# A change to a kernel

A Trainium2 kernel in raw Bass. Each change is traced through the code before it is run; then its result is given, and at the end why.

## The inputs

The reference program's inputs, by name, type and shape:

~~~text
L0_attn_x: float32 [4, 512, 256]
L0_attn_B: float32 [128, 256]
L0_attn_C: float32 [256, 128]
L0_attn_D: float32 [256]
L0_ffn_gate_w: float32 [8, 256]
L0_ffn_w1: float32 [8, 512, 256]
L0_ffn_w2: float32 [8, 256, 512]
L0_ffn_w3: float32 [8, 512, 256]
L0_c: float32 [4, 256]
L0_wmod: float32 [256, 1536]
~~~

## The kernel

This version passes the check below. Parts that the changes do not touch are left out, as marked.

~~~python
from contextlib import ExitStack
import concourse.bass as bass
from concourse import mybir
P = 128
BATCH, SEQ, D, NSTATE = 4, 512, 256, 128
E, I, TOPK = 8, 512, 2
TOKENS = BATCH * SEQ
TILES = TOKENS // P
PB = SEQ // P
KD = D // P
KI = I // P
W3 = KD * I
W2 = 2 * W3
WSTEP = W2 + KI * D
MROW = 3 * D
EPS = 1e-5
JITTER2 = 0.02
FAR = -3.0e38
FIRST_TILES = 1
LATER_TILES = 3
FIRST_CAP = FIRST_TILES * P
STATIC = E * (FIRST_TILES + LATER_TILES)
LATER = E * LATER_TILES
EXTRA = 4
EXTRA_MAX = (TOPK * TOKENS - TOPK * FIRST_CAP) // P - TOPK * LATER_TILES
COLS = LATER + EXTRA_MAX
HROW = 2 * D + E
RING = 9
YRING = 6
# ... lines 30 to 34 left out
ALU = mybir.AluOpType
ACT = mybir.ActivationFunctionType
AX_X = mybir.AxisListType.X
C_ID = 0
C_UP = C_ID + P
C_IOTA = C_UP + P
C_TOK = C_IOTA + P
C_TIE = C_TOK + 2 * TILES
C_TRASH = C_TIE + E
C_BEFORE = C_TRASH + 1
C_END = C_BEFORE + E * E
class Unit:
    def __init__(self, number, expert, tiles, blocks, first_step):
        self.number, self.expert, self.tiles, self.blocks = number, expert, tiles, blocks
        self.width = len(tiles) * P
        self.steps = range(first_step, first_step + KI // blocks)
def units():
    made, tile, step = [], 0, 0
    for count, blocks in ((FIRST_TILES, KI), (LATER_TILES, 1)):
        for e in range(E):
            made.append(Unit(len(made), e, range(tile, tile + count), blocks, step))
            tile += count
            step += KI // blocks
    return made
def build(nc, x_in, bT_in, c_in, dT_in, gw_in, w_in, cond_in, wmod_in, const_in, out):
    ctx = ExitStack()
    with ctx:
        def sb(name, cols, dt=F32):
            return ctx.enter_context(nc.sbuf_tensor(name, [P, cols], dt))
        def sem(name):
            return ctx.enter_context(nc.semaphore(name))
        h2_dram = nc.dram_tensor("h2_gb_comb_rows", (TOKENS, HROW), F32, kind="Internal").ap()
        mod_dram = nc.dram_tensor("mod_rows", (BATCH, 3 * D), F32, kind="Internal").ap()
# ... lines 68 to 77 left out
        WC = KD * BATCH
# ... lines 79 to 106 left out
        R = PB * E
        TE = TILES * E
        NP = TOPK * TILES
        NB = TOPK * PB
# ... lines 111 to 156 left out
        extra_off = sb("extra_off", EXTRA_MAX, I32)
        extra_gate = sb("extra_gate", EXTRA_MAX, I32)
        extra_used = sb("extra_used", 1, I32)
        warm_in = sb("warm_in", 512, BF16)
        SLOTS = E + COLS
        empty = sb("empty", SLOTS)
        token1 = sb("token1", SLOTS)
        row_from = sb("row_from", SLOTS, U32)
        row_to = sb("row_to", SLOTS, U32)
        plan = units()
        ROWS_LOW = 5
        assert ROWS_LOW * HROW <= 2 * KD * MROW and (RING - ROWS_LOW) * HROW <= BATCH * MROW
        rows = [wmod[:, n * HROW:(n + 1) * HROW] for n in range(ROWS_LOW)] + \
            [mod_all[:, n * HROW:(n + 1) * HROW] for n in range(RING - ROWS_LOW)]
        WIDE = LATER_TILES * P
        rowsT = [work[:, 0:KD * WIDE], hT[:, 0:KD * WIDE]]
        silu = [stateT[:, 0:I], first_hot[:, :].bitcast(F32)[:, 0:I]]
        actT_first = [work[:, KD * P:KD * P + I], hT[:, KD * P:KD * P + I]]
        actT_later = [x[:, 0:KI * WIDE], x[:, KI * WIDE:2 * KI * WIDE]]
        y_gated = [xhat2[0][:, n * D:(n + 1) * D] for n in range(PB)] + \
            [xhat2[1][:, I + n * D:I + (n + 1) * D] for n in range(YRING - PB)]
        act_ = xhat2[1][:, 0:I]
        assert KD * P + I <= KD * WIDE and 2 * KI * WIDE <= TILES * D
        def actT(unit):
            return (actT_first if unit.number < E else actT_later)[unit.number % 2]
        ident = const[:, C_ID:C_ID + P]
        iota = const[:, C_IOTA:C_IOTA + P]
        bank = [ctx.enter_context(nc.psum_tensor(f"bank{n}", [P, 512], F32)) for n in range(8)]
# ... lines 185 to 199 left out
        up1_ps = [bank[0], bank[3]]
        up3_ps = [bank[1], bank[4]]
        rowsT_ps = [bank[2], bank[7]]
        y_ps = [bank[5], bank[6]]
        actT_ps = bank[7]
# ... lines 205 to 269 left out
        table_ready = sem("extra_tile_tables_ready")
        rows_loaded = [sem(f"rows_gathered{n}") for n in range(RING)]
        rowsT_ps_ready = sem("rowsT_psum_ready")
        rowsT_ready = sem("rowsT_ready")
        up1_ready = sem("up1_psum_ready")
        up3_ready = sem("up3_psum_ready")
        silu_ready = sem("silu_ready")
        act_ready = sem("act_ready")
        actT_ps_ready = sem("actT_psum_ready")
        actT_ready = sem("actT_ready")
        y_ready = sem("y_psum_ready")
        y_gated_ready = sem("y_gated_ready")
        y_added = [sem(f"y_added_to_output{n}") for n in range(YRING)]
        block = ctx.enter_context(nc.Block())
        STEPS = plan[-1].steps[-1] + 1
        UNITS = len(plan)
        ALL = STATIC + EXTRA_MAX
        ALWAYS = STATIC + EXTRA
        def extra_tiles_used(engine):
            return engine.value_load(extra_used[0:1, 0:1], min_val=0, max_val=EXTRA_MAX)
        def extra_step(s):
            return STEPS + s - STATIC
        def extra_unit(s):
            return UNITS + s - STATIC
        def slot_column(s):
            if s < E or s >= STATIC:
                return s
            e, q = divmod(s - E, LATER_TILES)
            return E + q * E + e
        @block.sync
        def _(sp):
            def x_rows(ap, b, n):
                return ap[b * SEQ:(b + n) * SEQ, :].rearrange("(j p) d -> p j d", p=P)
            def tiles(t, b, n):
                return t[:, b * PB * D:(b + n) * PB * D].rearrange("p (j d) -> p j d", d=D)
            def load_expert(e):
                cut = e * WSTEP + W2
                for c0, c1 in ((e * WSTEP, cut), (cut, (e + 1) * WSTEP)):
                    sp.dma_start(w[:, c0:c1], w_in[:, c0:c1]).then_inc(w_loaded[e], 16)
            def store_x1(b):
                sp.wait_ge(x1_ready, 2 * b + 2)
                sp.dma_start(x_rows(out, b, 1), tiles(x, b, 1)).then_inc(x1_stored, 16)
            def store_h2(b):
                sp.wait_ge(h2_ready, b + 1)
                sp.dma_start(h2_dram[b * SEQ:(b + 1) * SEQ, 0:D].rearrange("(j p) d -> p j d", p=P),
                             tiles(h2, b % 2, 1)).then_inc(h2_stored[b], 16)
            def store_combine(b):
                sp.wait_ge(combine_ready, b + 1)
                sp.dma_start(h2_dram[b * SEQ:(b + 1) * SEQ, 2 * D:HROW].rearrange("(j p) e -> p j e", p=P),
                             combine[:, b * R:(b + 1) * R].rearrange("p (j e) -> p j e", e=E))\
                    .then_inc(comb_stored[b], 16)
            half = KD * MROW
            sp.dma_start(cond[:, :], cond_in).then_inc(cond_loaded, 16)
            sp.dma_start(tiles(x, 0, 1), x_rows(x_in, 0, 1)).then_inc(x_first_loaded, 16)
            sp.dma_start(wmod[:, 0:half], wmod_in[:, 0:half]).then_inc(wmod_a_loaded, 16)
            sp.dma_start(const[:, :], const_in).then_inc(const_loaded, 16)
# ... lines 326 to 362 left out
        def _(pool):
# ... lines 364 to 367 left out
            def power1(b):
                pool.wait_ge(var_ready, b + 1)
                pool.tensor_tensor(rstd[:, :], var_eps[:, :], minus_half[:, :], ALU.pow).then_inc(rstd_ready, 1)
            def power2(b):
                pool.wait_ge(var2_ready, b + 1)
                if b:
                    pool.wait_ge(xhat2_ready, PB * b)
                pool.tensor_tensor(rstd2[:, :], var_eps2[:, :], minus_half[:, :], ALU.pow).then_inc(rstd2_ready, 1)
                pool.wait_ge(rstd2_ready, b + 1)
                pool.tensor_tensor(shift2[:, :], minus_mean2[:, :], rstd2[:, :], ALU.mult).then_inc(shift2_ready, 1)
            def row(b, m):
                return mod_all[:, b * MROW + m * D:b * MROW + (m + 1) * D].unsqueeze(1).to_broadcast((P, PB, D))
            def h2_tiles(b):
                return h2[:, (b % 2) * PB * D:(b % 2 + 1) * PB * D].rearrange("p (j d) -> p j d", d=D)
            def scale_h2(b):
                pool.wait_ge(xhat2_ready, PB * (b + 1))
                if b >= 2:
                    pool.wait_ge(h2_stored[b - 2], 16)
                pool.tensor_tensor(h2_tiles(b), xhat2[b % 2].rearrange("p (j d) -> p j d", d=D), row(b, 1), ALU.mult)\
                    .then_inc(h2_scaled, 1)
            def shift_h2(b):
                pool.wait_ge(h2_scaled, b + 1)
                pool.tensor_tensor(h2_tiles(b), h2_tiles(b), row(b, 0), ALU.add).then_inc(h2_ready, 1)
            def fetch(s):
                h = s % RING
                if s >= RING:
                    pool.wait_ge(y_gated_ready, s - RING + 1)
                c = slot_column(s)
                source = h2_dram[0:SEQ, :] if s < E else h2_dram
                pool.indirect_dma_start(rows[h], None, source,
                                        bass.IndirectOffsetOnAxis(ap=row_from[:, c:c + 1], axis=0))\
                    .then_inc(rows_loaded[h], 16)
            def landed(s):
                if s >= 0:
                    pool.wait_ge(y_added[s % YRING], 16 * (s // YRING + 1))
            def add_back(s):
                pool.wait_ge(y_gated_ready, s + 1)
                c = slot_column(s)
                pool.indirect_dma_start(out, bass.IndirectOffsetOnAxis(ap=row_to[:, c:c + 1], axis=0),
                                        y_gated[s % YRING], None, compute_op=ALU.add)\
                    .then_inc(y_added[s % YRING], 16)
# ... lines 409 to 424 left out
            pool.wait_ge(h2_stored[0], 16)
            pool.wait_ge(gb_stored, 16 * BATCH)
            pool.wait_ge(comb_stored[0], 16)
            fetch(0)
            fetch(1)
            power2(3)
            scale_h2(2)
            fetch(2)
            shift_h2(2)
            fetch(3)
            scale_h2(3)
            shift_h2(3)
            pool.wait_ge(h2_ready, BATCH)
            for s in range(4, E):
                fetch(s)
            pool.wait_ge(x1_stored, 16 * BATCH)
            for u in plan:
                if u.number == E - 2:
                    pool.wait_ge(from_ready, 1)
                    for b in range(1, BATCH):
                        pool.wait_ge(h2_stored[b], 16)
                        pool.wait_ge(comb_stored[b], 16)
                if u.number >= E - 2 and u.number + 2 < UNITS:
                    for s in plan[u.number + 2].tiles:
                        fetch(s)
                if u.number == UNITS - 1:
                    for s in range(STATIC, ALWAYS):
                        fetch(s)
                if u.number:
                    for s in plan[u.number - 1].tiles:
                        landed(s)
                for s in u.tiles:
                    add_back(s)
            for s in plan[-1].tiles:
                landed(s)
            for s in range(STATIC, ALWAYS):
                if s > STATIC:
                    landed(s - 1)
                add_back(s)
            pool.wait_ge(table_ready, 1)
            used = extra_tiles_used(pool)
            with pool.If(used > EXTRA):
                fetch(ALWAYS)
                for s in range(ALWAYS, ALL):
                    if s + 1 < ALL:
                        fetch(s + 1)
                    landed(s - 1)
                    add_back(s)
                landed(ALL - 1)
            landed(ALWAYS - 1)
        @block.scalar
        def _(act):
            act.wait_ge(cond_loaded, 16)
            act.activation(cond_silu[:, :], cond[:, :], ACT.Silu).then_inc(cond_done, 1)
            def modulate(b):
                for k in range(KD):
                    act.wait_ge(xhatT_ready, KD * b + k + 1)
                    act.activation(hT[:, k * SEQ:(k + 1) * SEQ], xhatT_ps[k][:, :], ACT.Identity,
                                   bias=mod_col[:, k * BATCH + b:k * BATCH + b + 1],
                                   scale=mod_col[:, WC + k * BATCH + b:WC + k * BATCH + b + 1]).then_inc(hT_ready, 1)
            def state(b):
                act.wait_ge(state_ps_ready, b + 1)
                act.activation(stateT[:, :], state_ps[:, :], ACT.Tanh).then_inc(state_ready, 1)
# ... lines 488 to 503 left out
            def exponentials(b):
                act.wait_ge(below_ready, b + 1)
                act.activation(expo[:, :], below[:, :], ACT.Exp, scale=-1.0).then_inc(expo_ready, 1)
# ... lines 507 to 510 left out
            def diagonals(b):
                for k in range(KD):
                    last = act.activation(diag[:, b * D + k * P:b * D + (k + 1) * P], ident, ACT.Copy,
                                          scale=ga_d[:, k * BATCH + b:k * BATCH + b + 1])
                last.then_inc(diag_ready, 1)
            def copy_c_ga(n):
                act.wait_ge(c_ga_ps_ready, n + 1)
                act.activation(c_ga[:, n * 512:(n + 1) * 512], c_ga_ps[n][:, :], ACT.Copy).then_inc(c_ga_ready, 1)
# ... lines 519 to 526 left out
            for b in range(BATCH):
# ... lines 528 to 537 left out
                normalize2(b)
            def copy_rowsT(u):
                act.wait_ge(rowsT_ps_ready, u.number + 1)
                if len(u.tiles) == 1:
                    act.activation(rowsT[u.number % 2][:, 0:KD * P], rowsT_ps[0][:, 0:KD * P], ACT.Copy)\
                        .then_inc(rowsT_ready, 1)
                else:
                    act.activation(rowsT[u.number % 2][:, 0:u.width], rowsT_ps[0][:, 0:u.width], ACT.Copy)
                    act.activation(rowsT[u.number % 2][:, u.width:2 * u.width], rowsT_ps[1][:, 0:u.width], ACT.Copy)\
                        .then_inc(rowsT_ready, 1)
            def silu_step(st, width):
                act.wait_ge(up1_ready, st + 1)
                if st >= 2:
                    act.wait_ge(act_ready, st - 1)
                act.activation(silu[st % 2][:, 0:width], up1_ps[st % 2][:, 0:width], ACT.Silu).then_inc(silu_ready, 1)
            exponentials(1)
            copy_rowsT(plan[0])
# ... lines 555 to 560 left out
                        copy_rowsT(plan[u.number + 1])
                if u.number == 1:
                    exponentials(BATCH - 1)
            def copy_extra_rowsT(s):
                act.wait_ge(rowsT_ps_ready, extra_unit(s) + 1)
                act.activation(rowsT[s % 2][:, 0:KD * P], rowsT_ps[0][:, 0:KD * P], ACT.Copy).then_inc(rowsT_ready, 1)
            def extra(s, more):
                silu_step(extra_step(s), I)
                if more:
                    copy_extra_rowsT(s + 1)
                act.wait_ge(actT_ps_ready, s - STATIC + 1)
                act.activation(actT_first[0], actT_ps[:, :], ACT.Copy).then_inc(actT_ready, 1)
            copy_extra_rowsT(STATIC)
            for s in range(STATIC, ALWAYS):
                extra(s, s + 1 < ALWAYS)
            used = extra_tiles_used(act)
            with act.If(used > EXTRA):
                copy_extra_rowsT(ALWAYS)
                for s in range(ALWAYS, ALL):
                    extra(s, s + 1 < ALL)
        @block.tensor
        def _(pe):
            def transpose_xhat(b):
                pe.wait_ge(xhat_ready, b + 1)
                for k in range(KD):
                    for q in range(PB):
                        last = pe.transpose(xhatT_ps[k][:, q * P:(q + 1) * P],
                                            xhat[:, q * D + k * P:q * D + (k + 1) * P], ident)
                    last.then_inc(xhatT_ready, 1)
            def mod_rows(ps, half):
                for n, (col0, width) in enumerate(((0, 512), (512, 256))):
                    for k in range(KD):
                        c0 = (half * KD + k) * MROW + col0
                        last = pe.matmul(ps[n][0:BATCH, 0:width], cond_silu[:, k * BATCH:(k + 1) * BATCH],
                                         wmod[:, c0:c0 + width], start=(k == 0), stop=(k == KD - 1))
                return last
            def mod_columns(ps, ms):
                for n, m in enumerate(ms):
                    for c in range(KD):
                        last = pe.matmul(ps[:, n * WC + c * BATCH:n * WC + (c + 1) * BATCH],
                                         mod_row[0:BATCH, m * D + c * P:m * D + (c + 1) * P], ident[0:BATCH, 0:BATCH],
                                         start=True, stop=True)
                return last
            def keep_warm(n):
                for _ in range(n):
                    pe.matmul(warm_ps[:, :], warm_in[:, 0:P], warm_in[:, :], start=True, stop=True)
            def state_in(b):
                for k in range(KD):
                    pe.wait_ge(hT_ready, KD * b + k + 1)
                    last = pe.matmul(state_ps[:, :], bT[:, k * NSTATE:(k + 1) * NSTATE], hT[:, k * SEQ:(k + 1) * SEQ],
                                     start=(k == 0), stop=(k == KD - 1))
                last.then_inc(state_ps_ready, 1)
# ... lines 613 to 626 left out
            def transpose_xhat2(b):
                for q in range(PB):
                    pe.wait_ge(xhat2_ready, PB * b + q + 1)
                    for k in range(KD):
                        last = pe.transpose(h2T_ps[k][:, q * P:(q + 1) * P],
                                            xhat2[b % 2][:, q * D + k * P:q * D + (k + 1) * P], ident)
                last.then_inc(h2T_ps_ready, 1)
# ... lines 634 to 643 left out
            def totals(ps, tiles):
                for j in range(tiles):
                    pe.matmul(ps, ones_b[:, :], both[:, j * E:(j + 1) * E], start=(j == 0), stop=(j == tiles - 1))
# ... lines 647 to 654 left out
            def first_table():
                pe.wait_ge(first_hot_ready, 1)
                for n in range(NB):
                    last = pe.matmul(first_tab_ps, first_hot[:, n * P:(n + 1) * P], pick[:, n * E:(n + 1) * E],
                                     start=(n == 0), stop=(n == NB - 1))
                last.then_inc(first_tab_ready, 1)
# ... lines 661 to 671 left out
            def transpose_c(n):
                pe.wait_ge(hT_ready, n + 1)
                pe.wait_ge(c_scaled_ready, n + 1)
                for i in range(4):
                    last = pe.transpose(c_ga_ps[n][:, i * P:(i + 1) * P], c_scaled[:, (4 * n + i) * P:(4 * n + i + 1) * P],
                                        ident)
                last.then_inc(c_ga_ps_ready, 1)
# ... lines 679 to 708 left out
            def transpose_rows(u):
                if u.number >= 1:
                    pe.wait_ge(rowsT_ready, u.number)
                if u.number == E:
                    pe.wait_ge(from_ready, 1)
                for t, s in enumerate(u.tiles):
                    pe.wait_ge(rows_loaded[s % RING], 16 * (s // RING + 1))
                    for k in range(KD):
                        if len(u.tiles) == 1:
                            to = rowsT_ps[0][:, k * P:(k + 1) * P]
                        else:
                            to = rowsT_ps[k][:, t * P:(t + 1) * P]
                        last = pe.transpose(to, rows[s % RING][:, k * P:(k + 1) * P], ident)
                last.then_inc(rowsT_ps_ready, 1)
            def up(u, st, m):
                ps, done = (up3_ps, up3_ready) if m else (up1_ps, up1_ready)
                free = act_ready if m else silu_ready
                if st >= 2:
                    pe.wait_ge(free, st - 1)
                first = (st - u.steps[0]) * u.blocks
                for n in range(u.blocks):
                    for k in range(KD):
                        c0 = u.expert * WSTEP + m + k * I + (first + n) * P
                        last = pe.matmul(ps[st % 2][:, n * u.width:(n + 1) * u.width], w[:, c0:c0 + P],
                                         rowsT[u.number % 2][:, k * u.width:(k + 1) * u.width],
                                         start=(k == 0), stop=(k == KD - 1))
                last.then_inc(done, 1)
            def down(u):
                pe.wait_ge(act_ready, u.steps[-1] + 1)
                for t, s in enumerate(u.tiles):
                    if s >= 2:
                        pe.wait_ge(y_gated_ready, s - 1)
                    for k in range(KI):
                        c0 = u.expert * WSTEP + W2 + k * D
                        last = pe.matmul(y_ps[s % 2][:, 0:D], actT(u)[:, k * u.width + t * P:k * u.width + (t + 1) * P],
                                         w[:, c0:c0 + D], start=(k == 0), stop=(k == KI - 1))
                    last.then_inc(y_ready, 1)
            def later_ranks():
                pe.wait_ge(both_ready, BATCH)
# ... lines 748 to 760 left out
                    last = pe.matmul(tab_ps, lo_hot[:, n * P:(n + 1) * P], col_hot[:, n * COLS:(n + 1) * COLS],
                                     start=(n == 0), stop=(n == NP - 1))
                last.then_inc(tab_ready, 1)
            transpose_rows(plan[0])
            transpose_xhat2(BATCH - 1)
            for u in plan:
                pe.wait_ge(rowsT_ready, u.number + 1)
                if u.number == 0:
                    pe.wait_ge(first_from_ready, 1)
                if u.number < E:
                    pe.wait_ge(w_loaded[u.expert], 32)
                if u.number == 1:
                    pe.wait_ge(x1_ready, 2 * BATCH)
                up(u, u.steps[0], 0)
                if len(u.steps) > 1:
                    up(u, u.steps[0], W3)
                if u.number == 0:
# ... lines 778 to 789 left out
                for st in u.steps[1:]:
                    up(u, st, 0)
                    up(u, st, W3)
            def transpose_extra_rows(s):
                pe.wait_ge(rowsT_ready, extra_unit(s))
                pe.wait_ge(rows_loaded[s % RING], 16 * (s // RING + 1))
                for k in range(KD):
                    last = pe.transpose(rowsT_ps[0][:, k * P:(k + 1) * P], rows[s % RING][:, k * P:(k + 1) * P], ident)
                last.then_inc(rowsT_ps_ready, 1)
            def weight_column(s):
                return pe.value_load(extra_off[0:1, s - STATIC:s - STATIC + 1], min_val=0, max_val=(E - 1) * WSTEP)
            def extra_up(s, off):
                st = extra_step(s)
                pe.wait_ge(rowsT_ready, extra_unit(s) + 1)
                for m, ps, done, free in ((0, up1_ps, up1_ready, silu_ready), (W3, up3_ps, up3_ready, act_ready)):
                    pe.wait_ge(free, st - 1)
                    for k in range(KD):
                        last = pe.matmul(ps[st % 2][:, :], rowsT[s % 2][:, k * P:(k + 1) * P],
                                         w[:, bass.ds(off + m + k * I, I)], start=(k == 0), stop=(k == KD - 1))
                    last.then_inc(done, 1)
            def transpose_act(s):
                pe.wait_ge(act_ready, extra_step(s) + 1)
                for k in range(KI):
                    last = pe.transpose(actT_ps[:, k * P:(k + 1) * P], act_[:, k * P:(k + 1) * P], ident)
                last.then_inc(actT_ps_ready, 1)
            def extra_down(s, off):
                pe.wait_ge(actT_ready, s - STATIC + 1)
                pe.wait_ge(y_gated_ready, s - 1)
                for k in range(KI):
                    last = pe.matmul(y_ps[s % 2][:, 0:D], actT_first[0][:, k * P:(k + 1) * P],
                                     w[:, bass.ds(off + W2 + k * D, D)], start=(k == 0), stop=(k == KI - 1))
                last.then_inc(y_ready, 1)
            def extra_tiles(first, end):
                off = weight_column(first)
                for s in range(first, end):
                    extra_up(s, off)
                    if s > first:
                        extra_down(s - 1, before)
                    if s + 1 < end:
                        transpose_extra_rows(s + 1)
                    transpose_act(s)
                    before = off
                    if s + 1 < end:
                        off = weight_column(s + 1)
                extra_down(end - 1, before)
            pe.wait_ge(table_ready, 1)
            transpose_extra_rows(STATIC)
            down(plan[-1])
            extra_tiles(STATIC, ALWAYS)
            used = extra_tiles_used(pe)
            with pe.If(used > EXTRA):
                transpose_extra_rows(ALWAYS)
                extra_tiles(ALWAYS, ALL)
        @block.vector
        def _(dve):
            steps = [0]
            def link(ins):
                ins.then_inc(dve_done, 1)
                steps[0] += 1
                dve.wait_ge(dve_done, steps[0])
            def x_tile(b, q):
                return x[:, (b * PB + q) * D:(b * PB + q + 1) * D]
            def moments(st, mv):
                for q in range(PB):
                    last = dve.bn_aggr(mv[:, q * 2:(q + 1) * 2], st[:, q * 6:(q + 1) * 6])
                link(last)
            def statistics(b):
                for q in range(PB):
                    last = dve.bn_stats(stats[:, q * 6:(q + 1) * 6], x_tile(b, q))
                link(last)
                moments(stats, mean_var)
                dve.tensor_scalar(var_eps[:, :], mean_var[:, 1:2 * PB:2], EPS, None, ALU.add).then_inc(var_ready, 1)
            def normalize(b):
                dve.wait_ge(rstd_ready, b + 1)
# ... lines 864 to 886 left out
            def clamp_gate(out_, in_, t_sign, t_abs):
                dve.tensor_scalar(t_sign, in_, 0.0, 2.0, ALU.is_ge, ALU.mult)
                link(dve.scalar_tensor_tensor(t_abs, in_, -1.0, in_, ALU.mult, ALU.max))
                link(dve.tensor_scalar(t_abs, t_abs, 0.25, None, ALU.max))
                return dve.scalar_tensor_tensor(out_, t_sign, -1.0, t_abs, ALU.add, ALU.mult)
            def score(b, c):
                return logit[:, (b * TOPK + c) * R:(b * TOPK + c + 1) * R]
            def by_choice(ap):
                return ap.rearrange("p (c r) -> p c r", c=TOPK)
            def by_expert(ap):
                return ap.rearrange("p (n e) -> p n e", e=E)
            def best_of(t, b):
                return t[:, b * R:(b + 1) * R].rearrange("p (q e) -> p e q", e=E)[:, 0:TOPK, :]
# ... lines 900 to 952 left out
            def rows_of(c0, c1, ps, from_done, to_done):
                dve.tensor_scalar(row_from[:, c0:c1], ps, -1.0, 0.0, ALU.add, ALU.max)
                link(dve.tensor_copy(token1[:, c0:c1], ps))
                link(dve.tensor_scalar(empty[:, c0:c1], token1[:, c0:c1], 0.0, const[:, C_TRASH:C_TRASH + 1],
                                       ALU.is_equal, ALU.mult))
                dve.scalar_tensor_tensor(row_to[:, c0:c1], token1[:, c0:c1], -1.0, empty[:, c0:c1], ALU.add, ALU.add)\
                    .then_inc(from_done, 1)
            def first_rows():
                dve.wait_ge(first_tab_ready, 1)
                rows_of(0, E, first_tab_ps, first_from_ready, first_from_ready)
# ... lines 963 to 1005 left out
            def slot_hots(b):
                for n in range(b * NB, (b + 1) * NB):
                    j = b * PB + n % PB
                    last = dve.tensor_scalar(lo_hot[:, n * P:(n + 1) * P], iota_h[:, :], lo_f[:, n:n + 1],
                                             const[:, C_TOK + j:C_TOK + j + 1], ALU.is_equal, ALU.mult)
                last.then_inc(lo_hot_ready, 1)
            def later_rows():
                dve.wait_ge(tab_ready, 1)
                rows_of(E, SLOTS, tab_ps, from_ready, from_ready)
            def extra_tables():
                link(dve.tensor_scalar(extra_end[:, :], extra_first[:, :], 1.0 / P, None, ALU.mult))
                link(dve.tensor_tensor(extra_end[:, :], extra_end[:, :], extra_of[:, :], ALU.add))
                link(dve.tensor_tensor(by_expert(past[0:1, :]),
                                       iota[0:1, 0:EXTRA_MAX].unsqueeze(2).to_broadcast((1, EXTRA_MAX, E)),
                                       extra_end[0:1, :].unsqueeze(1).to_broadcast((1, EXTRA_MAX, E)), ALU.is_ge))
                link(dve.tensor_reduce(extra_expert[0:1, :], by_expert(past[0:1, :]), AX_X, ALU.add))
                link(dve.tensor_scalar(extra_expert[0:1, :], extra_expert[0:1, :], float(E - 1), None, ALU.min))
                dve.tensor_copy(extra_used[0:1, :], extra_end[0:1, E - 1:E])
                dve.tensor_scalar(extra_off[0:1, :], extra_expert[0:1, :], float(WSTEP), None, ALU.mult)
                dve.tensor_scalar(extra_gate[0:1, :], extra_expert[0:1, :], float(2 * D), None, ALU.add)\
                    .then_inc(table_ready, 1)
            def act_step(st, width, to, last_reader):
                dve.wait_ge(silu_ready, st + 1)
                dve.wait_ge(up3_ready, st + 1)
                if last_reader:
                    dve.wait_ge(y_ready, last_reader)
                dve.tensor_tensor(to, silu[st % 2][:, 0:width], up3_ps[st % 2][:, 0:width], ALU.mult).then_inc(act_ready, 1)
            def gate_y(s, gate_col):
                dve.wait_ge(y_ready, s + 1)
                if s >= YRING:
                    dve.wait_ge(y_added[s % YRING], 16 * (s // YRING))
                r = rows[s % RING]
                dve.scalar_tensor_tensor(y_gated[s % YRING], y_ps[s % 2][:, 0:D], gate_col, r[:, D:2 * D],
                                         ALU.mult, ALU.mult).then_inc(y_gated_ready, 1)
            def gate_unit(u):
                for s in u.tiles:
                    gate_y(s, rows[s % RING][:, 2 * D + u.expert:2 * D + u.expert + 1])
# ... lines 1043 to 1102 left out
            def first_unit(u, between=None):
                if u.number:
                    gate_unit(plan[u.number - 1])
                if between:
                    between()
                act_step(u.steps[0], u.width * u.blocks, actT(u)[:, 0:I], max(u.number - 1, 0))
# ... lines 1109 to 1128 left out
            extra_tables()
            first_unit(plan[7])
            dve.wait_ge(x1_stored, 16 * BATCH)
            for u in plan[E:]:
                for st in u.steps:
                    c0 = (st - u.steps[0]) * u.width
                    act_step(st, u.width, actT(u)[:, c0:c0 + u.width], u.tiles[0] - LATER_TILES if u.number >= E + 2 else 0)
                    if st == u.steps[0]:
                        gate_unit(plan[u.number - 1])
            def extra(first, end):
                for s in range(first, end):
                    dve.wait_ge(actT_ps_ready, s - STATIC)
                    act_step(extra_step(s), I, act_, 0)
                    if s > first:
                        gate_extra(s - 1)
                gate_extra(end - 1)
            def gate_extra(s):
                n = s - STATIC
                at = dve.value_load(extra_gate[0:1, n:n + 1], min_val=2 * D, max_val=HROW - 1)
                gate_y(s, rows[s % RING][:, bass.ds(at, 1)])
            gate_unit(plan[-1])
            extra(STATIC, ALWAYS)
            used = extra_tiles_used(dve)
            with dve.If(used > EXTRA):
                extra(ALWAYS, ALL)
def kernel(**inputs):
    import numpy as np
    import concourse.bacc as bacc
    from concourse.bass_utils import run_bass_kernel_spmd
    def rows_by_chunk(a):
        c = a.shape[0] // P
        return np.ascontiguousarray(a.reshape(c, P, -1).transpose(1, 0, 2).reshape(P, -1))
    def experts(a):
        t = a.transpose(0, 2, 1)
        e, n, m = t.shape
        return t.reshape(e, n // P, P, m).transpose(2, 0, 1, 3).reshape(P, e, -1)
    arr = {k: np.asarray(v) for k, v in inputs.items()}
    const = np.zeros((P, C_END), np.float32)
    const[:, C_ID:C_ID + P] = np.eye(P)
    const[:, C_UP:C_UP + P] = np.triu(np.ones((P, P)), 1)
    const[:, C_IOTA:C_IOTA + P] = np.arange(P)
    const[:, C_TOK:C_TOK + 2 * TILES] = 1 + np.arange(P)[:, None] + P * np.tile(np.arange(TILES), 2)
    const[:, C_TIE:C_TIE + E] = E - np.arange(E)
    const[:, C_BEFORE:C_BEFORE + E * E] = P * np.tril(np.ones((E, E)), -1).reshape(1, -1)
    const[:, C_TRASH] = TOKENS + 1 + np.arange(P)
    feeds = {
        "x_in": np.ascontiguousarray(arr["L0_attn_x"].reshape(TOKENS, D)),
        "bT_in": rows_by_chunk(arr["L0_attn_B"].T),
        "c_in": rows_by_chunk(arr["L0_attn_C"]),
        "dT_in": rows_by_chunk(arr["L0_attn_D"].reshape(D, 1)),
        "gw_in": rows_by_chunk(arr["L0_ffn_gate_w"].T),
        "w_in": np.concatenate([experts(arr["L0_ffn_" + n]) for n in ("w1", "w3", "w2")], axis=2).reshape(P, -1),
        "cond_in": rows_by_chunk(arr["L0_c"].T),
        "wmod_in": np.concatenate([rows_by_chunk(arr["L0_wmod"][:, h * MROW:(h + 1) * MROW]) for h in range(2)], axis=1),
        "const_in": const,
    }
    nc = bacc.Bacc("TRN2", target_bir_lowering=False, num_devices=1)
    aps = [nc.dram_tensor(n, a.shape, F32, kind="ExternalInput").ap() for n, a in feeds.items()]
    out = nc.dram_tensor("out", (TOKENS + P, D), F32, kind="ExternalOutput").ap()
    build(nc, *aps, out)
    r = run_bass_kernel_spmd(nc, [feeds], core_ids=[0])
    return r.results[0]["out"][:TOKENS].reshape(BATCH, SEQ, D)
~~~

## The check

Each version is built for the chip and then run in the instruction-level simulator with its race detector on. The run must end, and the outputs must be finite and agree with the reference within bounds. A version can fail by a data race, a semaphore race, a deadlock, NaN or inf, wrong values, a read of memory that it has not written, or a refusal by the build. The simulator fills memory that was never written with NaN and refuses most reads of bytes that still belong to an earlier tile.

## Change 1, to the kernel above

~~~diff
--- before.py
+++ after.py
@@ -43,19 +43,30 @@
 C_TRASH = C_TIE + E
 C_BEFORE = C_TRASH + 1
 C_END = C_BEFORE + E * E
+PACKED_AT = E + 6
 class Unit:
-    def __init__(self, number, expert, tiles, blocks, first_step):
-        self.number, self.expert, self.tiles, self.blocks = number, expert, tiles, blocks
+    def __init__(self, number, expert, tiles, columns, blocks, first_step):
+        self.number, self.expert, self.tiles, self.columns, self.blocks = number, expert, tiles, columns, blocks
         self.width = len(tiles) * P
         self.steps = range(first_step, first_step + KI // blocks)
+        self.packed = columns[0] - STATIC if expert is None else None
 def units():
-    made, tile, step = [], 0, 0
-    for count, blocks in ((FIRST_TILES, KI), (LATER_TILES, 1)):
-        for e in range(E):
-            made.append(Unit(len(made), e, range(tile, tile + count), blocks, step))
-            tile += count
-            step += KI // blocks
-    return made
+    made = []
+    def add(expert, columns, blocks):
+        tile = made[-1].tiles[-1] + 1 if made else 0
+        step = made[-1].steps[-1] + 1 if made else 0
+        made.append(Unit(len(made), expert, range(tile, tile + len(columns)), columns, blocks, step))
+    for e in range(E):
+        add(e, [e], KI)
+    for e in range(E):
+        if len(made) == PACKED_AT:
+            for n in range(EXTRA):
+                add(None, [STATIC + n], KI)
+        add(e, [E + q * E + e for q in range(LATER_TILES)], 1)
+    always = len(made)
+    for n in range(EXTRA, EXTRA_MAX):
+        add(None, [STATIC + n], KI)
+    return made[:always], made[always:]
 def build(nc, x_in, bT_in, c_in, dT_in, gw_in, w_in, cond_in, wmod_in, const_in, out):
     ctx = ExitStack()
     with ctx:
@@ -163,7 +174,8 @@
         token1 = sb("token1", SLOTS)
         row_from = sb("row_from", SLOTS, U32)
         row_to = sb("row_to", SLOTS, U32)
-        plan = units()
+        plan, more = units()
+        every = plan + more
         ROWS_LOW = 5
         assert ROWS_LOW * HROW <= 2 * KD * MROW and (RING - ROWS_LOW) * HROW <= BATCH * MROW
         rows = [wmod[:, n * HROW:(n + 1) * HROW] for n in range(ROWS_LOW)] + \
@@ -178,7 +190,7 @@
         act_ = xhat2[1][:, 0:I]
         assert KD * P + I <= KD * WIDE and 2 * KI * WIDE <= TILES * D
         def actT(unit):
-            return (actT_first if unit.number < E else actT_later)[unit.number % 2]
+            return (actT_first if unit.number < E or unit.expert is None else actT_later)[unit.number % 2]
         ident = const[:, C_ID:C_ID + P]
         iota = const[:, C_IOTA:C_IOTA + P]
         bank = [ctx.enter_context(nc.psum_tensor(f"bank{n}", [P, 512], F32)) for n in range(8)]
@@ -281,21 +293,11 @@
         y_gated_ready = sem("y_gated_ready")
         y_added = [sem(f"y_added_to_output{n}") for n in range(YRING)]
         block = ctx.enter_context(nc.Block())
-        STEPS = plan[-1].steps[-1] + 1
         UNITS = len(plan)
-        ALL = STATIC + EXTRA_MAX
-        ALWAYS = STATIC + EXTRA
         def extra_tiles_used(engine):
             return engine.value_load(extra_used[0:1, 0:1], min_val=0, max_val=EXTRA_MAX)
-        def extra_step(s):
-            return STEPS + s - STATIC
-        def extra_unit(s):
-            return UNITS + s - STATIC
-        def slot_column(s):
-            if s < E or s >= STATIC:
-                return s
-            e, q = divmod(s - E, LATER_TILES)
-            return E + q * E + e
+        def tiles_before(u):
+            return every[u.number - 2].tiles[-1] + 1 if u.number >= 2 else 0
         @block.sync
         def _(sp):
             def x_rows(ap, b, n):
@@ -388,11 +390,10 @@
             def shift_h2(b):
                 pool.wait_ge(h2_scaled, b + 1)
                 pool.tensor_tensor(h2_tiles(b), h2_tiles(b), row(b, 0), ALU.add).then_inc(h2_ready, 1)
-            def fetch(s):
+            def fetch(s, c):
                 h = s % RING
                 if s >= RING:
                     pool.wait_ge(y_gated_ready, s - RING + 1)
-                c = slot_column(s)
                 source = h2_dram[0:SEQ, :] if s < E else h2_dram
                 pool.indirect_dma_start(rows[h], None, source,
                                         bass.IndirectOffsetOnAxis(ap=row_from[:, c:c + 1], axis=0))\
@@ -400,9 +401,8 @@
             def landed(s):
                 if s >= 0:
                     pool.wait_ge(y_added[s % YRING], 16 * (s // YRING + 1))
-            def add_back(s):
+            def add_back(s, c):
                 pool.wait_ge(y_gated_ready, s + 1)
-                c = slot_column(s)
                 pool.indirect_dma_start(out, bass.IndirectOffsetOnAxis(ap=row_to[:, c:c + 1], axis=0),
                                         y_gated[s % YRING], None, compute_op=ALU.add)\
                     .then_inc(y_added[s % YRING], 16)
@@ -425,18 +425,18 @@
             pool.wait_ge(h2_stored[0], 16)
             pool.wait_ge(gb_stored, 16 * BATCH)
             pool.wait_ge(comb_stored[0], 16)
-            fetch(0)
-            fetch(1)
+            fetch(0, 0)
+            fetch(1, 1)
             power2(3)
             scale_h2(2)
-            fetch(2)
+            fetch(2, 2)
             shift_h2(2)
-            fetch(3)
+            fetch(3, 3)
             scale_h2(3)
             shift_h2(3)
             pool.wait_ge(h2_ready, BATCH)
             for s in range(4, E):
-                fetch(s)
+                fetch(s, s)
             pool.wait_ge(x1_stored, 16 * BATCH)
             for u in plan:
                 if u.number == E - 2:
@@ -445,33 +445,27 @@
                         pool.wait_ge(h2_stored[b], 16)
                         pool.wait_ge(comb_stored[b], 16)
                 if u.number >= E - 2 and u.number + 2 < UNITS:
-                    for s in plan[u.number + 2].tiles:
-                        fetch(s)
-                if u.number == UNITS - 1:
-                    for s in range(STATIC, ALWAYS):
-                        fetch(s)
+                    ahead = plan[u.number + 2]
+                    for s, c in zip(ahead.tiles, ahead.columns):
+                        fetch(s, c)
                 if u.number:
                     for s in plan[u.number - 1].tiles:
                         landed(s)
-                for s in u.tiles:
-                    add_back(s)
-            for s in plan[-1].tiles:
-                landed(s)
-            for s in range(STATIC, ALWAYS):
-                if s > STATIC:
-                    landed(s - 1)
-                add_back(s)
+                for s, c in zip(u.tiles, u.columns):
+                    add_back(s, c)
             pool.wait_ge(table_ready, 1)
             used = extra_tiles_used(pool)
             with pool.If(used > EXTRA):
-                fetch(ALWAYS)
-                for s in range(ALWAYS, ALL):
-                    if s + 1 < ALL:
-                        fetch(s + 1)
-                    landed(s - 1)
-                    add_back(s)
-                landed(ALL - 1)
-            landed(ALWAYS - 1)
+                fetch(more[0].tiles[0], more[0].columns[0])
+                for u in more:
+                    if u is not more[-1]:
+                        fetch(u.tiles[0] + 1, u.columns[0] + 1)
+                    for s in every[u.number - 1].tiles:
+                        landed(s)
+                    add_back(u.tiles[0], u.columns[0])
+                landed(more[-1].tiles[0])
+            for s in plan[-1].tiles:
+                landed(s)
         @block.scalar
         def _(act):
             act.wait_ge(cond_loaded, 16)
@@ -545,6 +539,10 @@
                     act.activation(rowsT[u.number % 2][:, 0:u.width], rowsT_ps[0][:, 0:u.width], ACT.Copy)
                     act.activation(rowsT[u.number % 2][:, u.width:2 * u.width], rowsT_ps[1][:, 0:u.width], ACT.Copy)\
                         .then_inc(rowsT_ready, 1)
+            def copy_actT(u):
+                act.wait_ge(actT_ps_ready, u.packed + 1)
+                act.wait_ge(y_ready, tiles_before(u))
+                act.activation(actT(u)[:, 0:I], actT_ps[:, :], ACT.Copy).then_inc(actT_ready, 1)
             def silu_step(st, width):
                 act.wait_ge(up1_ready, st + 1)
                 if st >= 2:
@@ -561,23 +559,16 @@
                         copy_rowsT(plan[u.number + 1])
                 if u.number == 1:
                     exponentials(BATCH - 1)
-            def copy_extra_rowsT(s):
-                act.wait_ge(rowsT_ps_ready, extra_unit(s) + 1)
-                act.activation(rowsT[s % 2][:, 0:KD * P], rowsT_ps[0][:, 0:KD * P], ACT.Copy).then_inc(rowsT_ready, 1)
-            def extra(s, more):
-                silu_step(extra_step(s), I)
-                if more:
-                    copy_extra_rowsT(s + 1)
-                act.wait_ge(actT_ps_ready, s - STATIC + 1)
-                act.activation(actT_first[0], actT_ps[:, :], ACT.Copy).then_inc(actT_ready, 1)
-            copy_extra_rowsT(STATIC)
-            for s in range(STATIC, ALWAYS):
-                extra(s, s + 1 < ALWAYS)
+                if u.expert is None:
+                    copy_actT(u)
             used = extra_tiles_used(act)
             with act.If(used > EXTRA):
-                copy_extra_rowsT(ALWAYS)
-                for s in range(ALWAYS, ALL):
-                    extra(s, s + 1 < ALL)
+                copy_rowsT(more[0])
+                for u in more:
+                    silu_step(u.steps[0], I)
+                    if u is not more[-1]:
+                        copy_rowsT(every[u.number + 1])
+                    copy_actT(u)
         @block.tensor
         def _(pe):
             def transpose_xhat(b):
@@ -709,6 +700,9 @@
             def transpose_rows(u):
                 if u.number >= 1:
                     pe.wait_ge(rowsT_ready, u.number)
+                    packed = every[u.number - 1].packed
+                    if packed and u.expert is not None:
+                        pe.wait_ge(actT_ready, packed)
                 if u.number == E:
                     pe.wait_ge(from_ready, 1)
                 for t, s in enumerate(u.tiles):
@@ -733,7 +727,7 @@
                                          rowsT[u.number % 2][:, k * u.width:(k + 1) * u.width],
                                          start=(k == 0), stop=(k == KD - 1))
                 last.then_inc(done, 1)
-            def down(u):
+            def static_down(u):
                 pe.wait_ge(act_ready, u.steps[-1] + 1)
                 for t, s in enumerate(u.tiles):
                     if s >= 2:
@@ -761,6 +755,37 @@
                     last = pe.matmul(tab_ps, lo_hot[:, n * P:(n + 1) * P], col_hot[:, n * COLS:(n + 1) * COLS],
                                      start=(n == 0), stop=(n == NP - 1))
                 last.then_inc(tab_ready, 1)
+            def weight_column(u):
+                return pe.value_load(extra_off[0:1, u.packed:u.packed + 1], min_val=0, max_val=(E - 1) * WSTEP)
+            def packed_up(u, off):
+                st = u.steps[0]
+                for m, ps, done, free in ((0, up1_ps, up1_ready, silu_ready), (W3, up3_ps, up3_ready, act_ready)):
+                    pe.wait_ge(free, st - 1)
+                    for k in range(KD):
+                        last = pe.matmul(ps[st % 2][:, :], rowsT[u.number % 2][:, k * P:(k + 1) * P],
+                                         w[:, bass.ds(off + m + k * I, I)], start=(k == 0), stop=(k == KD - 1))
+                    last.then_inc(done, 1)
+            def transpose_act(u):
+                pe.wait_ge(act_ready, u.steps[0] + 1)
+                if u is not plan[-1] and u is not more[-1]:
+                    pe.wait_ge(rowsT_ready, u.number + 2)
+                for k in range(KI):
+                    last = pe.transpose(actT_ps[:, k * P:(k + 1) * P], act_[:, k * P:(k + 1) * P], ident)
+                last.then_inc(actT_ps_ready, 1)
+            def packed_down(u):
+                off = weight_column(u)
+                s = u.tiles[0]
+                pe.wait_ge(actT_ready, u.packed + 1)
+                pe.wait_ge(y_gated_ready, s - 1)
+                for k in range(KI):
+                    last = pe.matmul(y_ps[s % 2][:, 0:D], actT(u)[:, k * P:(k + 1) * P],
+                                     w[:, bass.ds(off + W2 + k * D, D)], start=(k == 0), stop=(k == KI - 1))
+                last.then_inc(y_ready, 1)
+            def down(u):
+                if u.expert is None:
+                    packed_down(u)
+                else:
+                    static_down(u)
             transpose_rows(plan[0])
             transpose_xhat2(BATCH - 1)
             for u in plan:
@@ -771,6 +796,15 @@
                     pe.wait_ge(w_loaded[u.expert], 32)
                 if u.number == 1:
                     pe.wait_ge(x1_ready, 2 * BATCH)
+                if u.expert is None:
+                    pe.wait_ge(table_ready, 1)
+                    off = weight_column(u)
+                    packed_up(u, off)
+                    down(plan[u.number - 1])
+                    if u.number + 1 < UNITS:
+                        transpose_rows(plan[u.number + 1])
+                    transpose_act(u)
+                    continue
                 up(u, u.steps[0], 0)
                 if len(u.steps) > 1:
                     up(u, u.steps[0], W3)
@@ -790,56 +824,20 @@
                 for st in u.steps[1:]:
                     up(u, st, 0)
                     up(u, st, W3)
-            def transpose_extra_rows(s):
-                pe.wait_ge(rowsT_ready, extra_unit(s))
-                pe.wait_ge(rows_loaded[s % RING], 16 * (s // RING + 1))
-                for k in range(KD):
-                    last = pe.transpose(rowsT_ps[0][:, k * P:(k + 1) * P], rows[s % RING][:, k * P:(k + 1) * P], ident)
-                last.then_inc(rowsT_ps_ready, 1)
-            def weight_column(s):
-                return pe.value_load(extra_off[0:1, s - STATIC:s - STATIC + 1], min_val=0, max_val=(E - 1) * WSTEP)
-            def extra_up(s, off):
-                st = extra_step(s)
-                pe.wait_ge(rowsT_ready, extra_unit(s) + 1)
-                for m, ps, done, free in ((0, up1_ps, up1_ready, silu_ready), (W3, up3_ps, up3_ready, act_ready)):
-                    pe.wait_ge(free, st - 1)
-                    for k in range(KD):
-                        last = pe.matmul(ps[st % 2][:, :], rowsT[s % 2][:, k * P:(k + 1) * P],
-                                         w[:, bass.ds(off + m + k * I, I)], start=(k == 0), stop=(k == KD - 1))
-                    last.then_inc(done, 1)
-            def transpose_act(s):
-                pe.wait_ge(act_ready, extra_step(s) + 1)
-                for k in range(KI):
-                    last = pe.transpose(actT_ps[:, k * P:(k + 1) * P], act_[:, k * P:(k + 1) * P], ident)
-                last.then_inc(actT_ps_ready, 1)
-            def extra_down(s, off):
-                pe.wait_ge(actT_ready, s - STATIC + 1)
-                pe.wait_ge(y_gated_ready, s - 1)
-                for k in range(KI):
-                    last = pe.matmul(y_ps[s % 2][:, 0:D], actT_first[0][:, k * P:(k + 1) * P],
-                                     w[:, bass.ds(off + W2 + k * D, D)], start=(k == 0), stop=(k == KI - 1))
-                last.then_inc(y_ready, 1)
-            def extra_tiles(first, end):
-                off = weight_column(first)
-                for s in range(first, end):
-                    extra_up(s, off)
-                    if s > first:
-                        extra_down(s - 1, before)
-                    if s + 1 < end:
-                        transpose_extra_rows(s + 1)
-                    transpose_act(s)
-                    before = off
-                    if s + 1 < end:
-                        off = weight_column(s + 1)
-                extra_down(end - 1, before)
-            pe.wait_ge(table_ready, 1)
-            transpose_extra_rows(STATIC)
             down(plan[-1])
-            extra_tiles(STATIC, ALWAYS)
             used = extra_tiles_used(pe)
             with pe.If(used > EXTRA):
-                transpose_extra_rows(ALWAYS)
-                extra_tiles(ALWAYS, ALL)
+                transpose_rows(more[0])
+                for u in more:
+                    off = weight_column(u)
+                    pe.wait_ge(rowsT_ready, u.number + 1)
+                    packed_up(u, off)
+                    if u is not more[0]:
+                        down(every[u.number - 1])
+                    if u is not more[-1]:
+                        transpose_rows(every[u.number + 1])
+                    transpose_act(u)
+                down(more[-1])
         @block.vector
         def _(dve):
             steps = [0]
@@ -1129,28 +1127,36 @@
             extra_tables()
             first_unit(plan[7])
             dve.wait_ge(x1_stored, 16 * BATCH)
+            def packed_gate(u):
+                return dve.value_load(extra_gate[0:1, u.packed:u.packed + 1], min_val=2 * D, max_val=HROW - 1)
+            def gate_packed(u):
+                s = u.tiles[0]
+                gate_y(s, rows[s % RING][:, bass.ds(packed_gate(u), 1)])
+            def gate_any(u):
+                if u.expert is None:
+                    gate_packed(u)
+                else:
+                    gate_unit(u)
             for u in plan[E:]:
+                if u.expert is None:
+                    dve.wait_ge(actT_ps_ready, u.packed)
+                    act_step(u.steps[0], I, act_, 0)
+                    gate_any(plan[u.number - 1])
+                    continue
                 for st in u.steps:
                     c0 = (st - u.steps[0]) * u.width
-                    act_step(st, u.width, actT(u)[:, c0:c0 + u.width], u.tiles[0] - LATER_TILES if u.number >= E + 2 else 0)
+                    act_step(st, u.width, actT(u)[:, c0:c0 + u.width], tiles_before(u))
                     if st == u.steps[0]:
-                        gate_unit(plan[u.number - 1])
-            def extra(first, end):
-                for s in range(first, end):
-                    dve.wait_ge(actT_ps_ready, s - STATIC)
-                    act_step(extra_step(s), I, act_, 0)
-                    if s > first:
-                        gate_extra(s - 1)
-                gate_extra(end - 1)
-            def gate_extra(s):
-                n = s - STATIC
-                at = dve.value_load(extra_gate[0:1, n:n + 1], min_val=2 * D, max_val=HROW - 1)
-                gate_y(s, rows[s % RING][:, bass.ds(at, 1)])
-            gate_unit(plan[-1])
-            extra(STATIC, ALWAYS)
+                        gate_any(plan[u.number - 1])
+            gate_any(plan[-1])
             used = extra_tiles_used(dve)
             with dve.If(used > EXTRA):
-                extra(ALWAYS, ALL)
+                for u in more:
+                    dve.wait_ge(actT_ps_ready, u.packed)
+                    act_step(u.steps[0], I, act_, 0)
+                    if u is not more[0]:
+                        gate_any(every[u.number - 1])
+                gate_any(more[-1])
 def kernel(**inputs):
     import numpy as np
     import concourse.bacc as bacc
~~~

### Trace

1. Hunks, in order.
 - `units()` gives `plan` and `more`; `Unit` gains `columns` and `packed`.
 - `actT` picks the `actT_first` buffers for packed units.
 - `STEPS`, `ALL`, `ALWAYS` and `slot_column` go; `tiles_before` comes.
 - Pool: `fetch(s, c)` and `add_back(s, c)`; new tail and `If`.
 - Act: `copy_actT`, with `actT_ps_ready`, `y_ready` and `actT_ready`.
 - PE: an `actT_ready` wait in `transpose_rows`; `packed_up`, `packed_down`, `transpose_act` (bank 7); new `If`.
 - DVE: packed units in the `plan[E:]` loop, `tiles_before` as last reader, new `If`.

2. Numbers. P=128, KD=2, KI=4, STATIC=32, EXTRA_MAX=30-6=24, SLOTS=56.
 - Units 0..7: tiles 0..7, steps 0..7.
 - Units 8..13: tiles 8..25, steps 8..31.
 - Units 14..17 packed: tiles 26..29, columns 32..35, steps 32..35.
 - Units 18, 19 (experts 6, 7): tiles 30..32 and 33..35, steps 36..43.
 - `more`, units 20..39: tiles and columns 36..55, steps 44..63.
 - `packed` runs 0..3 and then 4..23, inside the 24 columns of `extra_off`. Expert e takes columns E+q*E+e, the value the old `slot_column` gave.

3. Are the tables written before the earlier reads? `rows_of(E, SLOTS, ...)` fills columns 8..55, and Pool waits `from_ready` at unit 6, before it fetches columns 32..35 at units 12..15. PE waits `table_ready` before its first `weight_column`. DVE loads `extra_gate` at unit 15, after `up3_ready` 33, which PE raised after that wait. Act reads `extra_used` after `up1_ready` counts that follow the same wait. All are ordered.

4. Pool rings. At u=12 `fetch(26)` needs `y_gated_ready` 18. At u=16 tiles 30..32 need 22..24; at u=17 tiles 33..35 need 25..27. `add_back(28)`, at the end of u=16, already needed 29. No fetch waits for a gate that depends on it. For `more`, `fetch(36)` needs 28, and `add_back(36)` follows `landed` of 33, 34 and 35. Every unit waits for the previous unit's tiles, so accumulating DMAs of different experts into one output row stay apart, which the Trainium skill's DMA page asks for. In `y_gated`, slot s%6 is guarded by `y_added[s % YRING]` at 16*(s//6). `landed(s)` comes before `add_back(s + 6)`, so its count is exact. After the `If`, the tail's 96 for tiles 33..35 is met on both branches.

5. Packed unit 14. PE: `packed_up` waits `silu_ready` and `act_ready` 31, which frees both banks of step 30. `down(13)` waits `act_ready` 32, and tile 25 waits `y_gated_ready` 24, that is, the gate of tile 23. DVE does that gate after `act_step(32)`, whose inputs PE issued before `down(13)`. No cycle. `transpose_rows(15)` follows, then `transpose_act(14)` with `act_ready` 33 and `rowsT_ready` 16. Act does `silu_step(32)`, then `copy_rowsT(plan[15])`, the 16th increment, and only then `copy_actT`. No cycle here either.

6. Bank 7 serves `rowsT_ps[1]` and `actT_ps`. Does `transpose_act(14)` meet unit 13's wide copy? `rowsT_ready` 16 is past it. `transpose_act(15)` against `copy_actT(14)`: `down(14)` comes before it and waits `actT_ready` 1. Wide `transpose_rows(18)` in u=17: `packed` of unit 17 is 3, so it waits `actT_ready` 3, meaning `copy_actT(16)` has ended. `transpose_act(17)` then waits `rowsT_ready` 19, after the wide copy. In `if packed`, the value 0 is false, but unit 15 is packed and uses bank 2 only.

7. Wide `transpose_rows(19)` in u=18: the previous `packed` is None, so no `actT_ready` wait. Could `copy_actT(17)` still be reading bank 7? `rowsT_ready` 19 does not cover it. `down(17)` waits `actT_ready` 4, so the order of `down(prev)` and `transpose_rows(next)` decides. Those lines (778-789) are left out. The printed buffers are evidence: unit 9's wide rowsT, `hT[:, 0:768]`, covers `actT_first[1]`, `hT[:, 256:768]`, which `down(7)` reads, and `copy_rowsT` waits only for `rowsT_ps_ready`. The passing version needs that order at unit 8 unless an unseen wait supplies it. The printed packed branch also puts `down` first. No printed line shows a fault.

8. SBUF reuse on the even side. `copy_actT(14)` writes `work[:, 256:768]`; its last reader is unit 12's up, finished before the bank 7 transposes since PE matmuls complete in program order (Trainium skill, TensorE page). `copy_actT(16)` waits `y_ready` 27, so `down(14)` has ended. `copy_rowsT(18)` overwrites `actT(16)`; in u=17 `down(16)` precedes `transpose_rows(18)`, whose completion count it waits for. On the odd side, rowsT(19) over `actT(17)` has the same structure as step 7.

9. `act_` is `xhat2[1][:, 0:512]`; the gated slots there begin at 512, so nothing overlaps. DVE waits `actT_ps_ready` `u.packed` before each overwrite: 0, 1, 2, 3, then 4 for unit 20. Older readers of `xhat2[1]` were Pool's `scale_h2(3)` and `transpose_xhat2(3)`, both ordered before the gather and PE chain that feeds unit 14.

10. `tiles_before`: unit 8 gives 7, unit 9 gives 8, unit 10 gives 11, as the old 14-3. Does 7 block DVE? `down(6)` waits `y_gated_ready` 5; DVE passed that when it gated unit 5 or 6 before this point. Unit 9's 8 needs `down(7)`, which needs 6. Unit 18 gives 29 and unit 19 gives 30; `down(17)` runs in PE u=18 and needs `y_gated_ready` 28 and `actT_ready` 4. Act's `copy_actT(17)` needs `y_ready` 28, raised in PE u=16. Their `x` halves were last read by `down(12)` and `down(13)`, both earlier.

11. Tail. Before the `If`, PE does `down(plan[-1])` and DVE `gate_any(plan[-1])`. In `more`, unit 20: `transpose_rows` (bank 2) waits `rowsT_ready` 20; `packed_up` waits 21; `transpose_act` waits `rowsT_ready` 22, given by `copy_rowsT` of unit 21. Unit 39 skips that wait, and `down(38)` has already waited `actT_ready` 23. `copy_actT(39)` waits `y_ready` 54, from `down(37)`; PE did that in unit 38. The last `down` waits `actT_ready` 24. Increments and waits balance on both branches.

12. Operands. The dynamic `bass.ds` reads, the activation from PSUM to SBUF and the scalar load are forms already used, with the same widths and bounds. `packed_down` loads its column again, giving the same value. No SBUF is added. Act's loop (555-560) is partly left out; `silu_step` with `u.width * u.blocks` would give 512, as DVE's `first_unit` uses, and no printed line contradicts that.

13. Weighing. The riskiest new access is bank 7, passed between wide row transposes and `transpose_act`. It is closed by `pe.wait_ge(actT_ready, packed)` entering unit 18, `pe.wait_ge(rowsT_ready, u.number + 2)`, and `packed_down`'s `actT_ready` wait. The residual doubt is the unseen order in u=18. The forecast is a pass.

Verdict before the run: it passes the check (chance of passing: 87 in 100).

### Result

The version passed the check. It also gave the right result on a Trainium2 chip.

## Why change 1 passed

A near version deadlocked:

~~~text
DeadlockException: Deadlock detected!
simulate(): machine quiescent with 19 timeline(s) still parked — deadlock:
  core 0 I-109: parked on SemWait { wait: SyncWait { sync_type: semaphore, id: 167, ant_name: Some("combine_weights_ready"), wait_mode: sem_ge_imm, wait_value: Some(4), wait_reg: None }, receive_overhead_ns: 0 }
  core 0 I-1452: parked on SemWait { wait: SyncWait { sync_type: semaphore, id: 195, ant_name: Some("actT_ready"), wait_mode: sem_ge_imm, wait_value: Some(4), wait_reg: None }, receive_overhead_ns: 12 }
[cut]
~~~

From that version to this one:

~~~diff
--- before.py
+++ after.py
@@ -701,6 +701,7 @@
                 if u.number >= 1:
                     pe.wait_ge(rowsT_ready, u.number)
-                    if every[u.number - 1].expert is not None and every[u.number - 2].expert is None:
-                        pe.wait_ge(actT_ready, EXTRA)
+                    packed = every[u.number - 1].packed
+                    if packed and u.expert is not None:
+                        pe.wait_ge(actT_ready, packed)
                 if u.number == E:
                     pe.wait_ge(from_ready, 1)
~~~

The fragile place is the new bank 7 guard in `transpose_rows`. `packed = every[u.number - 1].packed` under `if u.number >= 1` never indexes below 0, and `if packed and u.expert is not None` is false at unit 1, since unit 0 has `packed` None. It fires only at unit 18, waiting for `actT_ready` 3. `packed_down` of unit 16 has waited for 3 already, so it costs nothing.

The near version tested `every[u.number - 2].expert is None`. At unit 1 that is `every[-1]`, the last unit of `more`, whose expert is None, while unit 0 has one. So `transpose_rows(plan[1])` waited for `EXTRA`, 4. The four `copy_actT` increments come from units 14 to 17, after `transpose_act`, which the same PE stream issues later: a cycle. The message fits: I-1452 parks on `actT_ready` at 4, likely this wait. I-109, still at `combine_weights_ready` 4, is likely stalled downstream.

The other match, unit 19, would have been met, because `transpose_act` of unit 17 is already issued. The rule comes from the code: Python indexes -1 from the end, and a wait must not precede, on its own engine, the work that leads to its increment.

The trace in hindsight. The forecast was right. Steps 6 and 7 decided it by tracing bank 7 through units 14 to 19, and the counts there hold. Neither tried the guard at unit 1, where `packed` is None, so the start-up risk that broke the near version was not closed explicitly. Step 10 is false in "when it gated unit 5 or 6": `y_gated_ready` 5 is the fifth gate, of tile 4 in unit 4. Its conclusion stands. Step 13 names `pe.wait_ge(actT_ready, packed)` as a closing line; at unit 18 it only repeats the wait of `packed_down` for unit 16. Step 7 rested on left-out lines for `down(17)` before `transpose_rows(19)`; the clean run with the race detector supports that order. Step 12 took the left-out Act width by analogy; the pass agrees.

To carry over. When a new wait is guarded by a look back into a Python list of units, evaluate the guard at the first units, where an index of `u.number - 2` becomes -1 and selects the last unit, and check that the awaited increment does not depend on later work of the same engine.
